# A change to a kernel

A Trainium2 kernel in raw Bass. Each change is traced through the code before it is run; then its result is given, and at the end why.

## The inputs

From the reference program:

~~~python
kernel_name = 'mk_xattn_ffn_d1_seqx_r8_34cb50'
~~~

The reference program's inputs, by name, type and shape:

~~~text
x: float32 [4, 256, 256]
ctx_1024: float32 [4, 256, 128]
L0_xattn_in_proj_w: float32 [256, 128]
L0_xattn_conv_w: float32 [256, 4]
L0_xattn_conv_b: float32 [256]
L0_xattn_x_proj_w: float32 [40, 256]
L0_xattn_dt_proj_w: float32 [256, 8]
L0_xattn_dt_proj_b: float32 [256]
L0_xattn_A_log: float32 [256, 16]
L0_xattn_D: float32 [256]
L0_ffn_gate_w: float32 [1024, 256]
L0_ffn_gate_b: float32 [1024]
L0_ffn_val_w: float32 [1024, 256]
L0_ffn_val_b: float32 [1024]
L0_ffn_out_w: float32 [256, 1024]
L0_ffn_out_b: float32 [256]
~~~

## The kernel

This version passes the check below. Parts that the changes do not touch are left out, as marked.

~~~python
from contextlib import ExitStack
import concourse.bass as bass
from concourse import mybir
F32 = mybir.dt.float32
BF16 = mybir.dt.bfloat16
I32 = mybir.dt.int32
ALU = mybir.AluOpType
ACT = mybir.ActivationFunctionType
AX = mybir.AxisListType
P = 128
B, L, DM, DI = 4, 256, 128, 256
G, BG = 2, 2
EH, LB = DI // P, L // P
NS, DR, TAPS = 16, 8, 4
GT = BG * LB
W = BG * L
HID = 4 * DI
HT = HID // P
BANK = 512
CH = HID // BANK
MAGIC = 12582912.0
RSQRT_SEED = float(0x5F3759DF)
# ... lines 23 to 38 stand in the diff
        order += [f"gate{g}{t}{c}" for t in range(GT) for c in range(CH)]
        order += [f"val{g}{t}{c}" for t in range(GT) for c in range(CH)]
        for t in range(GT):
            order += [f"gt{g}{t}{k}" for k in range(CH)] + [f"out{g}{t}"]
    return {name: (i % 2, i // 2) for i, name in enumerate(order)}
def block_program(nc, x, ctx, in_proj_w, conv_w, conv_b, x_proj_w, dt_proj_w, dt_proj_b, A_log, D,
# ... lines 45 to 47 left out
    with stack:
        def sb(name, shape, dt=F32):
            return stack.enter_context(nc.sbuf_tensor(name, shape, dt))
        def pb(name, shape, dt=F32):
            return stack.enter_context(nc.psum_tensor(name, shape, dt))
        def sem(name):
# ... lines 54 to 60 stand in the diff
        convw = sb("convw", [P, EH, TAPS])
        convb = sb("convb", [P, EH])
        xproj = sb("xproj", [DR + 2 * NS, DI])
        dtw = sb("dtw", [P, EH, DR])
# ... lines 65 to 68 left out
        gw = wstage[:, 0].rearrange("p (t d) -> p t d", t=HT)
        vw = wstage[:, 1].rearrange("p (t d) -> p t d", t=HT)
        ow = wstage[:, 2].rearrange("p (t h) -> p t h", t=EH)
        gbias = sb("gbias", [SPLIT, HID])
        vbias = sb("vbias", [SPLIT, HID])
        obias = sb("obias", [P, DI])
        wtap = sb("wtap", [P, TAPS, EH, DM])
# ... lines 76 to 101 stand in the diff
        xhat = sb("xhat", [P, B * LB, DI])
        szT = sb("szT", [P, G, GT, DI])
        wabs = sb("wabs", [P, 4])
        wgam = sb("wgam", [P, 4])
        wrec = sb("wrec", [P, 4])
        junk = xhat[:].rearrange("p t d -> p (t d)")
# ... lines 108 to 110 left out
        grow = sb("grow", [SPLIT, HID], BF16)
        vrow = sb("vrow", [SPLIT, HID], BF16)
        bpart = wtapT[:].rearrange("p k h e -> p (k h e)").bitcast(BF16)[0:SPLIT].rearrange("p (m n) -> p m n", m=2)
# ... lines 114 to 119 left out
        acol = sb("acol", [SPLIT, W], BF16)
        qT = sb("qT", [P, 2, W], BF16)
        gv = wstage[:, 0:2].rearrange("p a b -> p (a b)").rearrange("p (t h) -> p t h", t=GT)
# ... lines 123 to 130 stand in the diff
        s_x = [sem(f"x_loaded{g}") for g in range(G)]
        s_w, s_bias = sem("weights_loaded"), sem("biases_loaded")
        s_out = sem("out_stored")
        s_pool, s_dve, s_act = sem("pool_chain"), sem("dve_chain"), sem("act_chain")
        s_ident, s_const = sem("ident_ready"), sem("constants_ready")
        full = [sem(f"work_full{i}") for i in range(2)]
        read = [sem(f"work_read{i}") for i in range(2)]
        s_wtap = sem("wtap_ready")
        s_xhat = sem("xhat_ready")
        s_cparts = sem("cparts_ready")
        s_expln = sem("exp_and_ln_ready")
# ... lines 142 to 148 stand in the diff
        s_wst = sem("wstate_ready")
        s_ysum = sem("ysum_steps")
        s_gated = sem("ysum_read")
        s_wabs, s_wrec, s_wmag, s_wclip = (sem(n) for n in ("wabs_ready", "wrec_ready", "wmag_ready", "wclip_ready"))
        s_bpool, s_bact = sem("bias_pool_steps"), sem("bias_act_steps")
        s_x1, s_x1b = sem("x1_ready"), sem("x1b_ready")
        s_apart, s_q, s_deq = sem("apart_ready"), sem("q_ready"), sem("dequant_ready")
        s_gq = sem("gq_ready")
        s_fin = sem("fin_ready")
        block = stack.enter_context(nc.Block())
        def wait_full(eng, name):
            bank, k = TILE[name]
            eng.wait_ge(full[bank], k + 1)
            return work[bank]
        def release(ins, name):
            ins.then_inc(read[TILE[name][0]], 1)
        def wait_read(eng, name):
            bank, k = TILE[name]
# ... lines 167 to 174 stand in the diff
                sp.dma_start(ctx_in[:, g * GT:(g + 1) * GT], ctx_v[:, g * GT:(g + 1) * GT]).then_inc(s_ctx[g], 16)
            for g in range(G):
                sp.dma_start(x_in[:, g * GT:(g + 1) * GT], x_v[:, g * GT:(g + 1) * GT]).then_inc(s_x[g], 16)
            sp.dma_start(gw, gate_w.rearrange("(t p) d -> p t d", p=P)).then_inc(s_w, 16)
            sp.dma_start(vw, val_w.rearrange("(t p) d -> p t d", p=P)).then_inc(s_w, 16)
            sp.dma_start(ow, out_w.rearrange("(t p) d -> p t d", p=P)).then_inc(s_w, 16)
            row = lambda v, n: v.rearrange("(a n) -> a n", a=1).to_broadcast([n, v.shape[0]])
            sp.dma_start(gbias[:], row(gate_b, SPLIT)).then_inc(s_bias, 16)
            sp.dma_start(vbias[:], row(val_b, SPLIT)).then_inc(s_bias, 16)
            sp.dma_start(obias[:], row(out_b, P)).then_inc(s_bias, 16)
            out_v = out.rearrange("b (c p) d -> p (b c) d", p=P)
            for k in range(G * GT):
                sp.wait_ge(s_fin, k + 1)
                sp.dma_start(out_v[:, k], fin[:, k % GT]).then_inc(s_out, 16)
            sp.wait_ge(s_out, 16 * G * GT)
        @block.gpsimd
        def _(pool):
            done = [0]
            def link(ins):
                done[0] += 1
                ins.then_inc(s_pool, 1)
                pool.wait_ge(s_pool, done[0])
# ... lines 197 to 233 stand in the diff
                    v = w.rearrange("p a b -> p (a b)")
                    nc.gpsimd.tensor_scalar(v, v, MAGIC + 1.0, MAGIC - 1.0, ALU.min, ALU.max).then_inc(s_wclip, 1)
            def scale_biases():
                pool.wait_ge(s_bias, 48)
                pool.wait_ge(s_wrec, 1)
                for m, v in enumerate((gbias, vbias)):
                    nc.gpsimd.tensor_scalar(v[:], v[:], wrec[0:SPLIT, m:m + 1], 1.0,
                                            ALU.mult, ALU.mult).then_inc(s_bpool, 1)
            def bias_rest(k):
                for m, v in enumerate((gbias, vbias)):
                    pool.wait_ge(s_bact, 2 * k + m + 1)
                    nc.gpsimd.tensor_tensor(v[:], v[:], bpart[:, m], ALU.subtract).then_inc(s_bpool, 1)
            def residual(g):
# ... lines 247 to 250 left out
                    last = nc.gpsimd.tensor_tensor(x1b[:, t], x1[:, t], obias[:], ALU.add)
# ... lines 252 to 258 stand in the diff
                        clip_weights()
# ... lines 260 to 267 left out
        def _(act):
            done = [0]
            def link(ins):
# ... lines 271 to 276 stand in the diff
                             (dtb, dt_proj_b.rearrange("(h p) -> p h", p=P)),
                             (alog, A_log.rearrange("(h p) k -> p h k", p=P)),
                             (dskip, D.rearrange("(h p) -> p h", p=P))):
# ... lines 280 to 297 stand in the diff
                    release(nc.scalar.activation(u[:, g, eh], t[:], ACT.Silu, bias=convb[:, eh:eh + 1]), f"xc{g}{eh}")
            def projections(g):
                t = wait_full(act, f"proj{g}")
# ... lines 301 to 309 stand in the diff
                    act.wait_ge(s_du, EH * (g - 1) + eh + 1)
                nc.scalar.activation(mag[:, eh], t[:], ACT.Abs, bias=dtb[:, eh:eh + 1])
                release(nc.scalar.activation(pre[:, eh], t[:], ACT.Identity, bias=dtb[:, eh:eh + 1]), f"pre{g}{eh}")
            def exp_ln(g, eh):
# ... lines 314 to 323 stand in the diff
                release(nc.scalar.activation(szT[:, g, b * LB:(b + 1) * LB].rearrange("p c e -> p (c e)"), t[:],
                                             ACT.Silu), f"z{k}")
            def decays(i):
                g, j = divmod(i, UNITS)
# ... lines 328 to 351 stand in the diff
                if m < 2:
                    dst = (gwT, vwT)[m][:, k // 2, (k % 2) * BANK:(k % 2 + 1) * BANK]
# ... lines 354 to 367 stand in the diff
                release(nc.scalar.activation(acol[:], t[0:SPLIT, :], ACT.Copy), name)
                for k in range(2):
                    t = wait_full(act, f"q{g}{k}")
                    release(nc.scalar.activation(qT[:, :, k * 2 * P:(k + 1) * 2 * P],
                                                 t[:].rearrange("p (d t) -> p d t", d=2), ACT.Copy, bias=-MAGIC),
                            f"q{g}{k}")
            def ffn_silu(g, t, c):
# ... lines 375 to 378 left out
                release(nc.scalar.activation(gv[:, t, c * BANK:(c + 1) * BANK], bank[:], ACT.Silu,
                                             scale=gam[:, 2, t:t + 1]), name)
            def ffn_hidden(g, step):
                t, k = divmod(step, 3)
                if k == CH:
                    return
                name = f"gt{g}{t}{k}"
                bank = wait_full(act, name)
                release(nc.scalar.activation(gT[:, t % 2, 4 * k:4 * k + 4].rearrange("p h t -> p (h t)"), bank[:],
                                             ACT.Copy, bias=-MAGIC), name)
            act.wait_ge(s_small, 16 * 6)
            channels(0)
# ... lines 391 to 439 stand in the diff
            for k in range(12):
                ffn_hidden(1, k)
        @block.vector
        def _(dve):
            done = [0]
            def link(ins):
                done[0] += 1
                ins.then_inc(s_dve, 1)
                dve.wait_ge(s_dve, done[0])
# ... lines 449 to 460 left out
            def normalise(dst, src, tiles):
# ... lines 462 to 466 left out
                link(last)
                rsqrt(nv[:, 1, 0:tiles], mv[:, 0:tiles, 1], tiles)
                for t in range(tiles):
# ... lines 470 to 484 stand in the diff
            def split_c(g):
                wait_read(dve, f"proj{g}")
                dve.wait_ge(s_const, 1)
                link(nc.vector.tensor_copy(split_hi[:], proj[:]))
                nc.vector.tensor_copy(cparts[32:64, g], split_hi[32:64])
                link(nc.vector.tensor_tensor(proj[64:CROW], proj[64:CROW], split_hi[64:CROW], ALU.subtract))
                link(nc.vector.tensor_copy(split_mid[64:CROW], proj[64:CROW]))
                nc.vector.tensor_copy(cparts[64:96, g], split_mid[64:96])
                link(nc.vector.tensor_tensor(proj[96:CROW], proj[96:CROW], split_mid[96:CROW], ALU.subtract))
# ... lines 494 to 502 stand in the diff
                link(nc.vector.tensor_tensor(delta[:, g, eh], t, lnw[:, eh], ALU.add))
# ... lines 504 to 520 stand in the diff
                if g:
                    dve.wait_ge(s_x1b, g)
                for b in range(BG):
                    wait_read(dve, f"z{BG * g + b}")
                v = x1.rearrange("p t e -> p (t e)")
                ins = nc.vector.tensor_tensor(v, ysum[:].rearrange("p t e -> p (t e)"),
# ... lines 527 to 532 left out
            def weight_scales():
                t = wait_full(dve, "wsum")
                release(nc.vector.tensor_scalar(wgam[:, 0:3], t[:, 0:3], 1.0 / (DI * HID), FLOOR, ALU.mult, ALU.max),
                        "wsum")
                wait_read(dve, "wsum")
                nc.vector.reciprocal(wrec[:, 0:3], wgam[:, 0:3]).then_inc(s_wrec, 1)
# ... lines 539 to 542 left out
            def ffn_input(g):
# ... lines 544 to 552 left out
                for t in range(GT):
                    nc.vector.tensor_scalar(hn[:, t], hn[:, t], gam[:, 1, t:t + 1], MAGIC,
                                            ALU.mult, ALU.add).then_inc(s_q, 1)
# ... lines 556 to 564 left out
            def ffn_value(g, t, c):
                name = f"val{g}{t}{c}"
                bank = wait_full(dve, name)
                wait_read(dve, f"gate{g}{t}{c}")
                v = gv[:, t, c * BANK:(c + 1) * BANK]
                release(nc.vector.scalar_tensor_tensor(v, bank[:], gam[:, 3, t:t + 1], v, ALU.mult, ALU.mult), name)
            def ffn_quantise(g, t):
                wait_read(dve, f"val{g}{t}{CH - 1}")
# ... lines 573 to 577 left out
                nc.vector.tensor_scalar(gv[:, t], gv[:, t], gam[:, 6, t:t + 1], MAGIC,
                                        ALU.mult, ALU.add).then_inc(s_gq, 1)
            def ffn_output(g, t):
                name = f"out{g}{t}"
                bank = wait_full(dve, name)
                dve.wait_ge(s_x1b, g + 1)
                if g:
                    dve.wait_ge(s_out, 16 * (GT * (g - 1) + GT))
                ins = nc.vector.scalar_tensor_tensor(fin[:, t], bank[:, 0:DI], gam[:, 7, t:t + 1], x1b[:, t],
                                                     ALU.mult, ALU.add)
# ... lines 588 to 605 stand in the diff
                scan(UNITS + j)
                if j:
                    weigh(UNITS + j - 1)
                if j == 0:
                    gate_and_add(0)
                    ffn_input(0)
                if 13 <= j < 21:
                    t, c = divmod(j - 13, CH)
                    ffn_value(0, t, c)
                    if c == CH - 1:
                        ffn_quantise(0, t)
                if j >= 24 and (j - 24) % 3 == 0:
                    ffn_output(0, (j - 24) // 3)
            weigh(2 * UNITS - 1)
            ffn_output(0, 3)
            gate_and_add(1)
            ffn_input(1)
            for t in range(GT):
                for c in range(CH):
# ... lines 625 to 629 left out
        def _(pe):
            def work_tile(name):
                bank, k = TILE[name]
                if k:
                    pe.wait_ge(read[bank], k)
                return work[bank]
            def fill(ins, name):
                ins.then_inc(full[TILE[name][0]], 1)
# ... lines 638 to 653 stand in the diff
                    t = work_tile(name)
                for eh in range(EH):
                    pe.wait_ge(s_wtap, EH * k + eh + 1)
                    o = ((k % 2) * EH + eh) * P
# ... lines 658 to 670 stand in the diff
                    wait_read(pe, "conv1")
                wait_read(pe, f"ctx{g}")
# ... lines 673 to 679 left out
            def project(g):
                name = f"proj{g}"
                t = work_tile(name)
                if g == 0:
                    wait_read(pe, "xproj")
                for eh in range(EH):
                    wait_read(pe, f"xc{g}{eh}")
# ... lines 687 to 699 stand in the diff
                wait_read(pe, f"proj{g}")
                if g == 0:
                    wait_read(pe, "dtw")
                fill(nc.tensor.matmul(t[:], lhsT=dtwT[:, eh], rhs=proj[0:DR], start=True, stop=True), name)
            def gates(k):
                name = f"z{k}"
                t = work_tile(name)
                pe.wait_ge(s_xhat, 1)
                for sb_ in range(LB):
                    for lb in range(LB):
# ... lines 710 to 722 stand in the diff
                                            rhs=ident[:], start=start and k % LB == 0, stop=True,
                                            is_transpose=True, skip_group_check=True)
                return last
            def skips(g):
                if g:
                    pe.wait_ge(s_gated, g)
# ... lines 729 to 756 stand in the diff
                fill(nc.tensor.matmul(t[:, 0:3], lhsT=ones[:], rhs=wabs[:, 0:3], start=True, stop=True), "wsum")
            def weight_rows(m, k):
                name = f"w{'gvo'[m]}{k}"
                t = work_tile(name)
                pe.wait_ge(s_wclip, m + 1)
                for b in range(4):
                    if m < 2:
                        src = (gw, vw)[m][:, (k % 2) * 4 + b, (k // 2) * P:(k // 2 + 1) * P]
                    else:
                        src = ow[:, b % 2, (2 * k + b // 2) * P:(2 * k + b // 2 + 1) * P]
                    last = turn(t[:, b * P:(b + 1) * P], src)
                fill(last, name)
# ... lines 769 to 784 left out
            def ffn_product(g, t, c, kind):
                name = f"{kind}{g}{t}{c}"
                bank = work_tile(name)
                if t == 0 and c == 0 and kind == "gate":
                    wait_read(pe, f"q{g}1")
                    wait_read(pe, "wv3")
                    pe.wait_ge(s_bact, 6)
                wT, rows = (gwT, grow) if kind == "gate" else (vwT, vrow)
# ... lines 793 to 798 left out
            def ffn_hidden(g, t, k):
                name = f"gt{g}{t}{k}"
                bank = work_tile(name)
                pe.wait_ge(s_gq, GT * g + t + 1)
                for h in range(4):
                    last = turn(bank[:, h * P:(h + 1) * P], gv[:, t, (4 * k + h) * P:(4 * k + h + 1) * P])
                fill(last, name)
            def ffn_output(g, t):
                name = f"out{g}{t}"
                bank = work_tile(name)
                wait_read(pe, f"gt{g}{t}{CH - 1}")
                for h in range(HT):
                    last = nc.tensor.matmul(bank[:, 0:DI], lhsT=gT[:, t % 2, h], rhs=owT[:, h], start=h == 0,
                                            stop=h == HT - 1)
                fill(last, name)
            def ffn_step(g, j):
                if j == 2:
                    ffn_columns(g)
                if 4 <= j < 20:
                    kind = "gate" if j < 12 else "val"
                    t, c = divmod((j - 4) % 8, CH)
                    ffn_product(g, t, c, kind)
                if j >= 20:
                    t, k = divmod(j - 20, 3)
                    if k < 2:
                        ffn_hidden(g, t, k)
                    else:
                        ffn_output(g, t)
            convolve(0)
# ... lines 828 to 863 stand in the diff
_INS = ["x", "ctx_1024", "L0_xattn_in_proj_w", "L0_xattn_conv_w", "L0_xattn_conv_b", "L0_xattn_x_proj_w",
# ... lines 865 to 880 left out
~~~

## The check

Each version is built for the chip and then run in the instruction-level simulator with its race detector on. The run must end, and the outputs must be finite and agree with the reference within bounds. A version can fail by a data race, a semaphore race, a deadlock, NaN or inf, wrong values, a read of memory that it has not written, or a refusal by the build. The simulator fills memory that was never written with NaN and refuses most reads of bytes that still belong to an earlier tile.

## Change 1, to the kernel above

~~~diff
--- before.py
+++ after.py
@@ -23,16 +23,16 @@
 EPS = 1e-5
 FLOOR = 1e-5
 QMAX = 127.0
-ND = 11
+NDR = 3
 NST = 3
-NG = 4
+NWS = 4
 UNITS = NS * EH
-CROW = 112
+CROW = P
+BIAS_AT = (20, 21, 25, 26, 30, 31)
 SPLIT = 96
 def work_tiles():
-    order = ["xproj", "dtw", "conv0", "conv1", "ctx0", "ctx1", "xc00", "xc01", "proj0", "b0",
-             "pre00", "pre01", "xc10", "xc11", "z0", "z1", "z2", "z3", "du00", "du01",
-             "proj1", "b1", "pre10", "pre11", "du10", "du11", "wsum"]
+    order = ["ctx0", "conv0", "conv1", "xproj", "dtw", "xc00", "xc01", "proj0", "pre00", "pre01",
+             "ctx1", "xc10", "xc11", "z0", "z1", "z2", "z3", "proj1", "pre10", "pre11", "wsum"]
     order += [f"w{m}{k}" for m in "gvo" for k in range(4)]
     for g in range(G):
         order += [f"acol{g}", f"q{g}0", f"q{g}1"]
@@ -54,7 +54,8 @@
             return stack.enter_context(nc.semaphore(name))
         ident = sb("ident", [P, P])
         ones = sb("ones", [P, P])
-        sel = sb("sel", [CROW, NS, P], BF16)
+        pick = sb("pick", [CROW, 2 * NS], BF16)
+        sel = sb("sel", [CROW, 2 * NS, P], BF16)
         ctx_in = sb("ctx_in", [P, B * LB, DM])
         x_in = sb("x_in", [P, B * LB, DI])
         inproj = sb("inproj", [P, EH, DM])
@@ -76,26 +77,23 @@
         wtapT = sb("wtapT", [P, TAPS, EH, P])
         ctxT = sb("ctxT", [P, G, BG, L + TAPS - 1])
         xpM = sb("xpM", [P, EH, CROW])
-        xpB = sb("xpB", [P, EH, NS])
         dtwT = sb("dtwT", [DR, EH, P])
         u = sb("u", [P, G, EH, W])
         proj = sb("proj", [CROW, W])
         split_hi = sb("split_hi", [CROW, W], BF16)
         split_mid = sb("split_mid", [CROW, W], BF16)
         cparts = sb("cparts", [CROW, G, W], BF16)
-        bcol = sb("bcol", [P, G, GT, NS])
+        bsb = sb("bsb", [P, 2, W])
         pre = sb("pre", [P, 2, W])
         mag = sb("mag", [P, 2, W])
         lnw = sb("lnw", [P, 2, W])
         delta = sb("delta", [P, G, EH, W])
-        du = sb("du", [P, 2, W])
-        duL = sb("duL", [P, G, GT, DI])
+        du = sb("du", [P, G, EH, W])
         aneg = sb("aneg", [P, EH, NS])
         skip = sb("skip", [P, G, EH, W])
-        decay = sb("decay", [P, ND, W])
-        drive_l = sb("drive_l", [P, 2, GT, DI])
+        drive = sb("drive", [P, NDR, EH, W])
         state = sb("state", [P, NST, W])
-        wstate = sb("wstate", [P, NG, W])
+        wstate = sb("wstate", [P, NWS, W])
         stats = sb("stats", [P, B * LB, 6])
         mv = sb("mv", [P, B * LB, 2])
         nv = sb("nv", [P, 4, B * LB])
@@ -123,8 +121,9 @@
         gT = sb("gT", [P, 2, HT, P], BF16)
         fin = wtap[:].rearrange("p k h e -> p (k h e)").rearrange("p (t d) -> p t d", t=GT)
         work = [pb(f"work{i}", [P, BANK]) for i in range(2)]
-        drive = [pb(f"drive{i}", [P, BANK]) for i in range(2)]
-        cwide = [pb(f"cwide{i}", [P, BANK]) for i in range(2)]
+        decay = [pb(f"decay{i}", [P, BANK]) for i in range(2)]
+        bwide = pb("bwide", [P, BANK])
+        cwide = pb("cwide", [P, BANK])
         ysum = pb("ysum", [P, GT, DI])
         s_first, s_small = sem("in_proj_and_taps_loaded"), sem("small_inputs_loaded")
         s_ctx = [sem(f"ctx_loaded{g}") for g in range(G)]
@@ -142,7 +141,9 @@
         s_du = sem("du_ready")
         s_skip = sem("skip_ready")
         s_decay = sem("decay_ready")
-        s_drive_l = sem("drive_l_ready")
+        s_forget = sem("first_decays_zero")
+        s_sel = sem("selector_ready")
+        s_bwide, s_bsb = sem("bwide_ready"), sem("bsb_ready")
         s_drive = sem("drive_ready")
         s_scan = sem("scan_done")
         s_cwide = sem("cwide_ready")
@@ -167,8 +168,6 @@
             eng.wait_ge(read[bank], k + 1)
         @block.sync
         def _(sp):
-            sp.dma_start(inproj[:], in_proj_w.rearrange("(h p) d -> p h d", p=P)).then_inc(s_first, 16)
-            sp.dma_start(convw[:], conv_w.rearrange("(h p) k -> p h k", p=P)).then_inc(s_first, 16)
             ctx_v = ctx.rearrange("b (c p) d -> p (b c) d", p=P)
             x_v = x.rearrange("b (c p) d -> p (b c) d", p=P)
             for g in range(G):
@@ -197,37 +196,31 @@
             link(nc.gpsimd.memset(ident[:], 0.0))
             nc.gpsimd.affine_select(out=ident[:], in_=ident[:], compare_op=ALU.not_equal, fill=1.0, base=0,
                                     pattern=[[-1, P]], channel_multiplier=1).then_inc(s_ident, 1)
-            nc.gpsimd.memset(ones[:], 1.0)
             nc.gpsimd.memset(xpM[:], 0.0)
             nc.gpsimd.memset(ctxT[:, :, :, 0:TAPS - 1], 0.0)
+            link(nc.gpsimd.memset(pick[:], 0.0))
+            for j in range(1, 4):
+                link(nc.gpsimd.affine_select(out=pick[:], in_=pick[:], compare_op=ALU.not_equal, fill=1.0,
+                                             base=-32 * j, pattern=[[-1, 2 * NS]], channel_multiplier=1))
+            nc.gpsimd.memset(ones[:], 1.0)
             nc.gpsimd.memset(apart[:], 0.0)
-            nc.gpsimd.memset(cparts[:], 0.0)
-            nc.gpsimd.memset(decay[:].rearrange("p n (b l) -> p (n b) l", b=BG)[:, :, 0:1], 0.0)
-            link(nc.gpsimd.memset(sel[:], 0.0))
-            for j in range(1, 4):
-                last = nc.gpsimd.affine_select(out=sel[:], in_=sel[:], compare_op=ALU.not_equal, fill=1.0,
-                                               base=-32 * j, pattern=[[-1, NS], [0, P]], channel_multiplier=1)
-                if j < 3:
-                    link(last)
-            last.then_inc(s_const, 1)
-            pool.wait_ge(s_small, 16 * 6)
-            for g in range(G):
+            nc.gpsimd.memset(cparts[:], 0.0).then_inc(s_const, 1)
+            def skip_terms(g):
                 for eh in range(EH):
                     wait_read(pool, f"xc{g}{eh}")
                     nc.gpsimd.tensor_scalar(skip[:, g, eh], u[:, g, eh], dskip[:, eh:eh + 1], 1.0,
                                             ALU.mult, ALU.mult).then_inc(s_skip, 1)
-            def scan_drive(g, n):
-                i = g * NS + n
-                if n == 0:
-                    wait_read(pool, f"b{g}")
-                    wait_read(pool, f"du{g}0")
-                    wait_read(pool, f"du{g}1")
-                if i >= 2:
-                    pool.wait_ge(s_drive, EH * (i - 1))
-                for t in range(GT):
-                    last = nc.gpsimd.tensor_scalar(drive_l[:, i % 2, t], duL[:, g, t], bcol[:, g, t, n:n + 1],
-                                                   1.0, ALU.mult, ALU.mult)
-                last.then_inc(s_drive_l, 1)
+            pool.wait_ge(s_small, 16 * 6)
+            skip_terms(0)
+            def scan_drive(m):
+                if m % NS == 0:
+                    pool.wait_ge(s_du, EH * (m // NS + 1))
+                pool.wait_ge(s_bsb, m + 1)
+                if m >= NDR:
+                    pool.wait_ge(s_scan, EH * (m - NDR + 1))
+                nc.gpsimd.tensor_tensor(drive[:, m % NDR], du[:, m // NS],
+                                        bsb[:, m % 2].unsqueeze(1).to_broadcast([P, EH, W]),
+                                        ALU.mult).then_inc(s_drive, 1)
             def clip_weights():
                 for m, w in enumerate((gw, vw, ow)):
                     pool.wait_ge(s_wmag, m + 1)
@@ -252,7 +245,9 @@
                 last.then_inc(s_x1b, 1)
             for g in range(G):
                 for n in range(NS):
-                    scan_drive(g, n)
+                    scan_drive(g * NS + n)
+                    if g == 0 and n == 4:
+                        skip_terms(1)
                     if g == 0 and n == 8:
                         scale_biases()
                     if g == 0 and n == 9:
@@ -271,6 +266,8 @@
                 done[0] += 1
                 ins.then_inc(s_act, 1)
                 act.wait_ge(s_act, done[0])
+            act.dma_start(inproj[:], in_proj_w.rearrange("(h p) d -> p h d", p=P)).then_inc(s_first, 16)
+            act.dma_start(convw[:], conv_w.rearrange("(h p) k -> p h k", p=P)).then_inc(s_first, 16)
             for dst, src in ((xproj, x_proj_w),
                              (dtw, dt_proj_w.rearrange("(h p) k -> p h k", p=P)),
                              (convb, conv_b.rearrange("(h p) -> p h", p=P)),
@@ -280,18 +277,19 @@
                 with nc.allow_non_contiguous_dma(reason="a few hundred numbers"):
                     act.dma_start(dst[:], src).then_inc(s_small, 16)
             act.wait_ge(s_const, 1)
-            t = wait_full(act, "xproj")
-            v = t[:, 0:EH * 64].rearrange("p (h k) -> p h k", h=EH)
-            nc.scalar.activation(xpM[:, :, 0:DR], v[:, :, 0:DR], ACT.Copy)
-            for j in range(1, 4):
-                nc.scalar.activation(xpM[:, :, 32 * j:32 * j + NS], v[:, :, DR + NS:DR + 2 * NS], ACT.Copy)
-            release(nc.scalar.activation(xpB[:], v[:, :, DR:DR + NS], ACT.Copy), "xproj")
-            t = wait_full(act, "dtw")
-            release(nc.scalar.activation(dtwT[:], t[0:DR, 0:EH * P].rearrange("p (h e) -> p h e", h=EH), ACT.Copy), "dtw")
+            nc.scalar.activation(sel[:], pick[:].unsqueeze(2).to_broadcast([CROW, 2 * NS, P]),
+                                 ACT.Copy).then_inc(s_sel, 1)
             for k in range(2):
                 t = wait_full(act, f"conv{k}")
                 release(nc.scalar.activation(wtapT[:, 2 * k:2 * k + 2].rearrange("p k h e -> p (k h e)"), t[:],
                                              ACT.Copy), f"conv{k}")
+            t = wait_full(act, "xproj")
+            v = t[:, 0:EH * 64].rearrange("p (h k) -> p h k", h=EH)
+            for j in range(1, 4):
+                nc.scalar.activation(xpM[:, :, 32 * j:32 * j + 2 * NS], v[:, :, DR:DR + 2 * NS], ACT.Copy)
+            release(nc.scalar.activation(xpM[:, :, 0:DR], v[:, :, 0:DR], ACT.Copy), "xproj")
+            t = wait_full(act, "dtw")
+            release(nc.scalar.activation(dtwT[:], t[0:DR, 0:EH * P].rearrange("p (h e) -> p h e", h=EH), ACT.Copy), "dtw")
             def channels(g):
                 for eh in range(EH):
                     t = wait_full(act, f"xc{g}{eh}")
@@ -301,9 +299,6 @@
                 if g:
                     act.wait_ge(s_cparts, g)
                 release(nc.scalar.activation(proj[:], t[0:CROW, :], ACT.Copy), f"proj{g}")
-                t = wait_full(act, f"b{g}")
-                release(nc.scalar.activation(bcol[:, g].rearrange("p t n -> p (t n)"), t[:, 0:GT * NS], ACT.Copy),
-                        f"b{g}")
             def pre_delta(g, eh):
                 t = wait_full(act, f"pre{g}{eh}")
                 if g:
@@ -314,10 +309,11 @@
                 wait_read(act, f"pre{g}{eh}")
                 link(nc.scalar.activation(mag[:, eh], mag[:, eh], ACT.Exp, scale=-1.0))
                 nc.scalar.activation(lnw[:, eh], mag[:, eh], ACT.Ln, bias=1.0).then_inc(s_expln, 1)
-            def du_rows(g, eh):
-                t = wait_full(act, f"du{g}{eh}")
-                release(nc.scalar.activation(duL[:, g, :, eh * P:(eh + 1) * P],
-                                             t[:].rearrange("p (t e) -> p t e", t=GT), ACT.Copy), f"du{g}{eh}")
+            def spread_b(m):
+                act.wait_ge(s_bwide, m + 1)
+                if m >= 2:
+                    act.wait_ge(s_drive, m - 1)
+                nc.scalar.activation(bsb[:, m % 2], bwide[:], ACT.Copy).then_inc(s_bsb, 1)
             def gates(k):
                 t = wait_full(act, f"z{k}")
                 g, b = divmod(k, BG)
@@ -328,24 +324,25 @@
                 n, eh = divmod(j, EH)
                 if j < EH:
                     act.wait_ge(s_du, EH * g + eh + 1)
-                if i >= ND:
-                    act.wait_ge(s_scan, i - ND + 1)
-                v = decay[:, i % ND].rearrange("p (b l) -> p b l", b=BG)
+                if i == 0:
+                    act.wait_ge(s_forget, 1)
+                if i >= 2:
+                    act.wait_ge(s_scan, i - 1)
+                v = decay[i % 2][:].rearrange("p (b l) -> p b l", b=BG)
                 d = delta[:, g, eh].rearrange("p (b l) -> p b l", b=BG)
                 nc.scalar.activation(v[:, :, 1:L], d[:, :, 1:L], ACT.Exp,
                                      scale=aneg[:, eh, n:n + 1]).then_inc(s_decay, 1)
-            def weight_sums():
-                act.wait_ge(s_w, 48)
-                for m, w in enumerate((gw, vw, ow)):
-                    if m:
-                        act.wait_ge(s_wabs, m)
-                    nc.scalar.activation(junk[:], w.rearrange("p a b -> p (a b)"), ACT.Abs,
-                                         accum_out=wabs[:, m:m + 1]).then_inc(s_wabs, 1)
-            def weight_rounds():
+            def weight_sum(m):
+                if m == 0:
+                    act.wait_ge(s_w, 48)
+                else:
+                    act.wait_ge(s_wabs, m)
+                nc.scalar.activation(junk, (gw, vw, ow)[m].rearrange("p a b -> p (a b)"), ACT.Abs,
+                                     accum_out=wabs[:, m:m + 1]).then_inc(s_wabs, 1)
+            def weight_round(m):
                 act.wait_ge(s_wrec, 1)
-                for m, w in enumerate((gw, vw, ow)):
-                    v = w.rearrange("p a b -> p (a b)")
-                    nc.scalar.activation(v, v, ACT.Copy, bias=MAGIC, scale=wrec[:, m:m + 1]).then_inc(s_wmag, 1)
+                v = (gw, vw, ow)[m].rearrange("p a b -> p (a b)")
+                nc.scalar.activation(v, v, ACT.Copy, bias=MAGIC, scale=wrec[:, m:m + 1]).then_inc(s_wmag, 1)
             def weight_rows(m, k):
                 name = f"w{'gvo'[m]}{k}"
                 t = wait_full(act, name)
@@ -354,14 +351,14 @@
                 else:
                     dst = owT[:, 2 * k:2 * k + 2].rearrange("p h d -> p (h d)")
                 release(nc.scalar.activation(dst, t[:], ACT.Copy, bias=-MAGIC), name)
-            def bias_part(k):
-                for m, (v, rows) in enumerate(((gbias, grow), (vbias, vrow))):
-                    act.wait_ge(s_bpool, 2 * k + m + 1)
-                    r = slice(32 * k, 32 * k + 32)
-                    last = nc.scalar.activation(rows[r], v[r], ACT.Copy)
-                    if k < 2:
-                        last = nc.scalar.activation(bpart[:, m], v[:], ACT.Copy)
-                    last.then_inc(s_bact, 1)
+            def bias_part(k, m):
+                v, rows = ((gbias, grow), (vbias, vrow))[m]
+                act.wait_ge(s_bpool, 2 * k + m + 1)
+                r = slice(32 * k, 32 * k + 32)
+                last = nc.scalar.activation(rows[r], v[r], ACT.Copy)
+                if k < 2:
+                    last = nc.scalar.activation(bpart[:, m], v[:], ACT.Copy)
+                last.then_inc(s_bact, 1)
             def ffn_columns(g):
                 name = f"acol{g}"
                 t = wait_full(act, name)
@@ -391,49 +388,50 @@
             projections(0)
             pre_delta(0, 0)
             pre_delta(0, 1)
-            channels(1)
-            for k in range(B):
-                gates(k)
+            nc.scalar.preload_act_table_set("natural_log_exp_and_others")
             link(nc.scalar.activation(aneg[:], alog[:], ACT.Exp))
             link(nc.scalar.activation(aneg[:], aneg[:], ACT.Copy, scale=-1.0))
             exp_ln(0, 0)
             exp_ln(0, 1)
-            du_rows(0, 0)
-            du_rows(0, 1)
+            spread_b(0)
+            spread_b(1)
             for j in range(UNITS):
                 decays(j)
-                if j == 4:
-                    weight_sums()
+                if j % EH == 0:
+                    spread_b(j // EH + 2)
+                if j == 1:
+                    channels(1)
+                    for k in range(B):
+                        gates(k)
+                if j == 6:
+                    projections(1)
                 if j == 8:
-                    projections(1)
                     pre_delta(1, 0)
+                if j == 9:
                     exp_ln(1, 0)
-                if j == 9:
+                if j == 10:
                     pre_delta(1, 1)
+                if j == 11:
                     exp_ln(1, 1)
-                if j in (14, 15):
-                    du_rows(1, j - 14)
-                if j == 18:
-                    weight_rounds()
-                if j == 20:
-                    bias_part(0)
-                if j == 26:
-                    bias_part(1)
-                if j == 31:
-                    bias_part(2)
+                if j in (4, 5, 7):
+                    weight_sum(min(j - 4, 2))
+                if j in (15, 16, 17):
+                    weight_round(j - 15)
                 if 19 <= j < 31:
                     weight_rows((j - 19) // 4, (j - 19) % 4)
+                if j in BIAS_AT:
+                    bias_part(*divmod(BIAS_AT.index(j), 2))
             for j in range(UNITS):
                 decays(UNITS + j)
-                if j == 9:
+                if j % EH == 0 and UNITS + j < 2 * UNITS - 2 * EH:
+                    spread_b((UNITS + j) // EH + 2)
+                if j == 4:
                     ffn_columns(0)
-                if j == 14:
+                if j == 7:
                     for k in range(GT * CH):
                         ffn_silu(0, k // CH, k % CH)
-                if j >= 28:
-                    ffn_hidden(0, j - 28)
-            for k in range(4, 12):
-                ffn_hidden(0, k)
+                if j >= 20:
+                    ffn_hidden(0, j - 20)
             ffn_columns(1)
             for k in range(GT * CH):
                 ffn_silu(1, k // CH, k % CH)
@@ -470,15 +468,19 @@
                     last = nc.vector.tensor_scalar(dst[:, t], src[:, t], mv[:, t, 0:1], nv[:, 1, t:t + 1],
                                                    ALU.subtract, ALU.mult)
                 return last
+            for t in decay:
+                last = nc.vector.memset(t[:].rearrange("p (b l) -> p b l", b=BG)[:, :, 0:1], 0.0)
+            last.then_inc(s_forget, 1)
             dve.wait_ge(s_first, 32)
             for k in range(TAPS):
                 for eh in range(EH):
                     nc.vector.tensor_scalar(wtap[:, k, eh], inproj[:, eh], convw[:, eh, k:k + 1], None,
                                             ALU.mult).then_inc(s_wtap, 1)
-            for g in range(G):
+            def context(g):
                 t = wait_full(dve, f"ctx{g}")
                 release(nc.vector.tensor_copy(ctxT[:, g, :, TAPS - 1:],
                                               t[:].rearrange("p (b l) -> p b l", b=BG)), f"ctx{g}")
+            context(0)
             for g in range(G):
                 dve.wait_ge(s_x[g], 16)
             normalise(xhat, x_in, B * LB).then_inc(s_xhat, 1)
@@ -494,9 +496,7 @@
                 nc.vector.tensor_copy(cparts[96:CROW, g], proj[96:CROW]).then_inc(s_cparts, 1)
             def deltas(g, eh):
                 dve.wait_ge(s_expln, EH * g + eh + 1)
-                t = du[:, eh]
-                if g:
-                    wait_read(dve, f"du{g - 1}{eh}")
+                t = du[:, g, eh]
                 link(nc.vector.tensor_scalar(t, mag[:, eh], 1.0, -1.0, ALU.add, ALU.add))
                 link(nc.vector.tensor_tensor(t, t, mag[:, eh], ALU.subtract))
                 link(nc.vector.scalar_tensor_tensor(t, pre[:, eh], 0.0, t, ALU.max, ALU.subtract))
@@ -504,17 +504,17 @@
                 nc.vector.tensor_tensor(t, delta[:, g, eh], u[:, g, eh], ALU.mult).then_inc(s_du, 1)
             def scan(i):
                 dve.wait_ge(s_decay, i + 1)
-                dve.wait_ge(s_drive, i + 1)
+                dve.wait_ge(s_drive, i // EH + 1)
                 if i >= NST:
                     dve.wait_ge(s_wst, i - NST + 1)
-                nc.vector.tensor_tensor_scan(state[:, i % NST], decay[:, i % ND], drive[i % 2][:], 0.0,
+                nc.vector.tensor_tensor_scan(state[:, i % NST], decay[i % 2][:], drive[:, i // EH % NDR, i % EH], 0.0,
                                              ALU.mult, ALU.add).then_inc(s_scan, 1)
             def weigh(i):
                 dve.wait_ge(s_scan, i + 1)
                 dve.wait_ge(s_cwide, i // EH + 1)
-                if i >= NG:
-                    dve.wait_ge(s_ysum, i - NG + 1)
-                nc.vector.tensor_tensor(wstate[:, i % NG], state[:, i % NST], cwide[i // EH % 2][:],
+                if i >= NWS:
+                    dve.wait_ge(s_ysum, i - NWS + 1)
+                nc.vector.tensor_tensor(wstate[:, i % NWS], state[:, i % NST], cwide[:],
                                         ALU.mult).then_inc(s_wst, 1)
             def gate_and_add(g):
                 dve.wait_ge(s_ysum, UNITS * (g + 1))
@@ -588,18 +588,19 @@
                 ins.then_inc(s_fin, 1)
                 dve.wait_ge(s_fin, g * GT + t + 1)
                 release(nc.vector.tensor_copy(nv[:, 0, 0:1], nv[:, 0, 0:1]), name)
+            split_c(0)
             deltas(0, 0)
             deltas(0, 1)
-            split_c(0)
+            context(1)
             for j in range(UNITS):
                 scan(j)
                 if j:
                     weigh(j - 1)
-                if j in (8, 9):
-                    deltas(1, j - 8)
-                if j == 10:
+                if j == 8:
                     split_c(1)
-                if j == 13:
+                if j in (11, 13):
+                    deltas(1, (j - 11) // 2)
+                if j == 12:
                     weight_scales()
             weigh(UNITS - 1)
             for j in range(UNITS):
@@ -638,16 +639,15 @@
             def turn(dst, src, **flags):
                 return nc.tensor.matmul(dst, lhsT=src, rhs=ident[0:src.shape[0], 0:src.shape[0]], start=True,
                                         stop=True, is_transpose=True, **flags)
+            def context(g):
+                name = f"ctx{g}"
+                t = work_tile(name)
+                pe.wait_ge(s_ctx[g], 16)
+                for k in range(GT):
+                    last = turn(t[:, k * P:(k + 1) * P], ctx_in[:, g * GT + k])
+                fill(last, name)
             pe.wait_ge(s_ident, 1)
-            pe.wait_ge(s_small, 16 * 6)
-            t = work_tile("xproj")
-            for eh in range(EH):
-                last = turn(t[:, eh * 64:eh * 64 + DR + 2 * NS], xproj[:, eh * P:(eh + 1) * P])
-            fill(last, "xproj")
-            t = work_tile("dtw")
-            for eh in range(EH):
-                last = turn(t[0:DR, eh * P:(eh + 1) * P], dtw[:, eh])
-            fill(last, "dtw")
+            context(0)
             for k in range(TAPS):
                 name = f"conv{k // 2}"
                 if k % 2 == 0:
@@ -658,13 +658,15 @@
                     last = turn(t[:, o:o + P], wtap[:, k, eh])
                 if k % 2:
                     fill(last, name)
-            for g in range(G):
-                name = f"ctx{g}"
-                t = work_tile(name)
-                pe.wait_ge(s_ctx[g], 16)
-                for k in range(GT):
-                    last = turn(t[:, k * P:(k + 1) * P], ctx_in[:, g * GT + k])
-                fill(last, name)
+            pe.wait_ge(s_small, 16 * 6)
+            t = work_tile("xproj")
+            for eh in range(EH):
+                last = turn(t[:, eh * 64:eh * 64 + DR + 2 * NS], xproj[:, eh * P:(eh + 1) * P])
+            fill(last, "xproj")
+            t = work_tile("dtw")
+            for eh in range(EH):
+                last = turn(t[0:DR, eh * P:(eh + 1) * P], dtw[:, eh])
+            fill(last, "dtw")
             def convolve(g):
                 if g == 0:
                     pe.wait_ge(s_const, 1)
@@ -687,13 +689,6 @@
                     last = nc.tensor.matmul(t[0:CROW, :], lhsT=xpM[:, eh], rhs=u[:, g, eh], start=eh == 0,
                                             stop=eh == EH - 1)
                 fill(last, name)
-                name = f"b{g}"
-                t = work_tile(name)
-                for k in range(GT):
-                    for eh in range(EH):
-                        last = nc.tensor.matmul(t[:, k * NS:(k + 1) * NS], lhsT=u[:, g, eh, k * P:(k + 1) * P],
-                                                rhs=xpB[:, eh], start=eh == 0, stop=eh == EH - 1)
-                fill(last, name)
             def pre_delta(g, eh):
                 name = f"pre{g}{eh}"
                 t = work_tile(name)
@@ -710,13 +705,6 @@
                         o = lb * DI + sb_ * P
                         last = turn(t[:, o:o + P], xhat[:, k * LB + sb_, lb * P:(lb + 1) * P])
                 fill(last, name)
-            def du_rows(g, eh):
-                name = f"du{g}{eh}"
-                t = work_tile(name)
-                pe.wait_ge(s_du, EH * g + eh + 1)
-                for k in range(GT):
-                    last = turn(t[:, k * P:(k + 1) * P], du[:, eh, k * P:(k + 1) * P])
-                fill(last, name)
             def add_to_y(src, g, eh, start):
                 for k in range(GT):
                     last = nc.tensor.matmul(ysum[:, k, eh * P:(eh + 1) * P], lhsT=src[:, k * P:(k + 1) * P],
@@ -729,28 +717,34 @@
                 for eh in range(EH):
                     pe.wait_ge(s_skip, EH * g + eh + 1)
                     add_to_y(skip[:, g, eh], g, eh, eh == 0)
-            def drive_step(i):
-                g, j = divmod(i, UNITS)
-                n, eh = divmod(j, EH)
-                pe.wait_ge(s_drive_l, g * NS + n + 1)
-                if i >= 2:
-                    pe.wait_ge(s_scan, i - 1)
-                for k in range(GT):
-                    last = turn(drive[i % 2][:, k * P:(k + 1) * P],
-                                drive_l[:, (g * NS + n) % 2, k, eh * P:(eh + 1) * P])
-                last.then_inc(s_drive, 1)
-                if eh == 0:
-                    m = i // EH
-                    if n == 0:
-                        pe.wait_ge(s_cparts, g + 1)
-                    if m >= 2:
-                        pe.wait_ge(s_wst, EH * (m - 1))
-                    nc.tensor.matmul(cwide[m % 2][:], lhsT=sel[:, n], rhs=cparts[:, g], start=True,
-                                     stop=True).then_inc(s_cwide, 1)
+            def spread_b(m):
+                if m % NS == 0:
+                    pe.wait_ge(s_cparts, m // NS + 1)
+                if m == 0:
+                    pe.wait_ge(s_sel, 1)
+                if m:
+                    pe.wait_ge(s_bsb, m)
+                nc.tensor.matmul(bwide[:], lhsT=sel[:, m % NS], rhs=cparts[:, m // NS], start=True,
+                                 stop=True).then_inc(s_bwide, 1)
+            def spread_c(m):
+                if m:
+                    pe.wait_ge(s_wst, EH * m)
+                nc.tensor.matmul(cwide[:], lhsT=sel[:, NS + m % NS], rhs=cparts[:, m // NS], start=True,
+                                 stop=True).then_inc(s_cwide, 1)
             def sum_step(i):
                 g, j = divmod(i, UNITS)
                 pe.wait_ge(s_wst, i + 1)
-                add_to_y(wstate[:, i % NG], g, j % EH, False).then_inc(s_ysum, 1)
+                add_to_y(wstate[:, i % NWS], g, j % EH, False).then_inc(s_ysum, 1)
+            def scan_step(i):
+                m = i // EH
+                if i % EH == 0 and m + 2 < G * NS:
+                    spread_b(m + 2)
+                if i % EH == 0 and m:
+                    spread_c(m)
+                if i == UNITS + 1:
+                    skips(1)
+                if i:
+                    sum_step(i - 1)
             def weight_sum():
                 t = work_tile("wsum")
                 pe.wait_ge(s_wabs, 3)
@@ -828,36 +822,27 @@
             project(0)
             pre_delta(0, 0)
             pre_delta(0, 1)
+            context(1)
+            spread_b(0)
+            spread_c(0)
+            spread_b(1)
             convolve(1)
             for k in range(B):
                 gates(k)
-            du_rows(0, 0)
-            du_rows(0, 1)
             skips(0)
             for j in range(UNITS):
-                drive_step(j)
-                if j >= 2:
-                    sum_step(j - 2)
-                if j == 2:
+                scan_step(j)
+                if j == 4:
                     project(1)
-                if j in (3, 4):
-                    pre_delta(1, j - 3)
-                if j in (10, 11):
-                    du_rows(1, j - 10)
-                if j == 12:
+                if j in (6, 7):
+                    pre_delta(1, j - 6)
+                if j == 9:
                     weight_sum()
-                if 16 <= j < 28:
-                    weight_rows((j - 16) // 4, (j - 16) % 4)
-            drive_step(UNITS)
-            drive_step(UNITS + 1)
-            sum_step(UNITS - 2)
-            sum_step(UNITS - 1)
-            skips(1)
-            for j in range(2, UNITS):
-                drive_step(UNITS + j)
-                sum_step(UNITS + j - 2)
+                if 17 <= j < 29:
+                    weight_rows((j - 17) // 4, (j - 17) % 4)
+            for j in range(UNITS):
+                scan_step(UNITS + j)
                 ffn_step(0, j)
-            sum_step(2 * UNITS - 2)
             sum_step(2 * UNITS - 1)
             for j in range(2, UNITS):
                 ffn_step(1, j)
~~~

### Trace

1. The hunks, in the diff's order.
 - Constants: NDR=3, NWS=4, CROW=128. `work_tiles()` loses b*/du* and is reordered.
 - Buffers: `pick` is added and `sel` becomes [128,32,128]. `xpB`, `bcol`, `duL` and `drive_l` go. `bsb` is added, and `du` and `drive` are reshaped in SBUF.
 - PSUM: `decay` x2, `bwide`, `cwide`, `ysum`.
 - Semaphores: s_forget, s_sel, s_bwide and s_bsb are new; s_drive_l goes.
 - Sync: the first two loads move to ACT.
 - Pool: `pick` is built, `skip_terms`, and `scan_drive(m)` multiplies `du` by `bsb`.
 - ACT: `sel` copy, setup order, `spread_b`, `decays` into PSUM, and a new schedule in the loop.
 - DVE: decay memsets, `context`, scan/weigh indices, earlier `split_c`.
 - PE: `context`, setup order, `spread_b`, `spread_c`, `scan_step`, new schedule.

2. Space. In KiB per partition, removed: decay 22, drive_l 8, duL 8, bcol and xpB under 1. Added: drive 12, du +4, bsb 4, sel +4. SBUF shrinks. PSUM: work 2 banks, decay 2, bwide 1, cwide 1, ysum 4·256·4 bytes = 2 banks, which makes 8 of 8. It fits.

3. Operand legality. `tensor_tensor_scan` reads `decay` (PSUM) and `drive` (SBUF), and `weigh` reads `state` (SBUF) and `cwide` (PSUM). The Trainium skill's PSUM page allows a VectorE instruction one tensor input from PSUM, so both stand. Pool's `scan_drive` reads `du` and `bsb`, both SBUF, so the rule that GpSimd cannot touch PSUM is kept; ACT's `spread_b` does the PSUM read. `preload_act_table_set` is a builder call whose behaviour the printed lines do not show.

4. Selector and projected rows. `pick` is zeroed and then filled at p = 32j + n for j=1..3, n=0..31, each step linked. The later `cparts` memset raises s_const, and ACT waits for it before `sel`. PE's `spread_b(0)` waits `s_sel` 1. `xpM` columns 32j..32j+31 take B then C, so `sel[:, n]` selects B and `sel[:, NS+n]` selects C. `proj` rows 32, 64 and 96 onwards carry the hi, mid and low parts after `split_c`. Row 127 lies within CROW=128. The values hold.

5. First decay columns. Could the scan read column 0 unwritten? DVE memsets `[:, :, 0:1]` of both decay banks and raises s_forget, and `decays(0)` waits for it. ACT then writes only 1:L, so column 0 stays zero.

6. Tile positions, from (i % 2, i // 2) over the new list:
 - Indices: ctx0 0, conv0 1, conv1 2, xproj 3, dtw 4, xc00 5, xc01 6, proj0 7, pre00 8, pre01 9, ctx1 10, xc10 11, xc11 12, z0 13, z1 14.
 - Bank 1 in order: conv0, xproj, xc00, proj0, pre01, xc10, z0.
 - z0 is therefore (1, 6), and `work_tile("z0")` does `pe.wait_ge(read[1], 6)`. The sixth release on bank 1 is the one of xc10.

7. PE setup order against that list: ctx0, conv0, conv1, xproj, dtw, xc00, xc01, proj0, pre00, pre01, ctx1. All match. Releases: DVE `context(0)` for ctx0, and ACT for conv0, conv1, xproj, dtw, xc0*, proj0 and pre0*. None of these waits on anything later, so this stretch runs.

8. The middle of the setup. PE `spread_b(0)` waits s_cparts 1, which comes from DVE `split_c(0)` once proj0 is read; s_bwide becomes 1. `spread_c(0)` has no wait. `spread_b(1)` waits s_bsb 1: ACT's `spread_b(0)` waits s_bwide 1 and follows `exp_ln(0, 1)`, which needs only the pre0* reads. So s_bsb reaches 1, PE issues `spread_b(1)` and s_bwide becomes 2. ACT `spread_b(1)` passes and s_bsb becomes 2.

9. PE continues with `convolve(1)`. xc10 needs read[1] >= 5, met by pre01. It also waits for the ctx1 read, which DVE makes in `context(1)` after `deltas(0, 1)`; that needs s_expln 2, already given. xc11 is (0, 6) and needs read[0] >= 6, that is ctx0, conv1, dtw, xc01, pre00, ctx1: met. Both tiles are filled. PE then enters `gates(0)` and waits read[1] >= 6, the release of xc10.

10. Who releases xc10? ACT in `channels(1)`, by `release(... f"xc{g}{eh}")`. In the new ACT schedule this stands in the loop under `if j == 1:`. In the old one `channels(1)` came before the loop.

11. ACT's first loop trip, with j=0: `decays(0)` waits s_du 1 and s_forget 1 and passes. Then `if j % EH == 0: spread_b(j // EH + 2)` with EH=2 calls `spread_b(2)`, whose first line is `act.wait_ge(s_bwide, m + 1)`, i.e. 3. ACT's instruction stream is in order, so j=1 and `channels(1)` lie behind this wait.

12. Who gives s_bwide its third increment? Only PE's `spread_b` raises it. Calls before the loop: `spread_b(0)` and `spread_b(1)`. The third is `scan_step(0)`, by `if i % EH == 0 and m + 2 < G * NS: spread_b(m + 2)`. On PE this comes after `convolve(1)`, all four `gates(k)` and `skips(0)`.

13. The cycle: ACT at `spread_b(2)` needs s_bwide 3; PE gives it only after `gates(0)`; `gates(0)` needs read[1] 6; ACT gives it only in `channels(1)`, after `spread_b(2)`. Could another release raise read[1] to 6? Bank 1 is released once per tile, and the five earlier tiles are spent. No other engine reads xc10 with a release: Pool and PE only `wait_read` it. The TensorE queue's early LDWEIGHTS pull does not help, since the wait itself blocks the MATMULs in program order. No timing breaks this cycle.

14. What the others do meanwhile. Pool's `scan_drive(0)` and `(1)` run and raise s_drive to 2, then `scan_drive(2)` waits s_bsb 3. DVE does `scan(0)`, then `scan(1)` waits s_decay 2. All halt, and s_drive being raised does not help, because `spread_b(2)` waits s_bwide before its s_drive wait.

15. Earlier faults? `bwide` is rewritten only after s_bsb counts the ACT read, and `bsb` slot 2 % 2 waits s_drive 1. `du` has a slot per g. The moved loads on ACT keep s_first at 32 for DVE. `ones` and `apart` are used only after the halt. No race turns up before the cycle.

16. Weighing: space, operand legality, selector values and the early semaphores close. The ACT and PE cycle is certain on every schedule and is met at the first loop trip, before any output is stored. The run should stop with ACT on s_bwide >= 3 and PE on work_read1 >= 6: a deadlock.

Verdict before the run: it deadlocks (chance of passing: 3 in 100).

### Result

The version deadlocked.

~~~text
DeadlockException: Deadlock detected!
simulate(): machine quiescent with 6 timeline(s) still parked — deadlock:
  Core 0: ACT waits for PE, PE waits for ACT.
  Core 0: ACT is stuck at I-295 (EventSemaphore, just before kernel.py:316): bwide_ready (Sem127) is 2 and must be >= 3. PE I-1764 (Matmult, kernel.py:727) would add 1, but comes 28 instructions after I-1730, where PE is stuck; 29 more instructions would add to it.
  Core 0: PE is stuck at I-1730 (EventSemaphore, just before kernel.py:640): work_read1 (Sem117) is 5 and must be >= 6. ACT I-300 (Activation, kernel.py:296) would add 1, but comes 4 instructions after I-295, where ACT is stuck; 41 more instructions would add to it.
  Core 0: PL is stuck at I-116 (TensorTensor, kernel.py:221): bsb_ready (Sem128) is 2 and must be >= 3. ACT I-296 (Activation, kernel.py:316) would add 1, but comes 1 instruction after I-295, where ACT is stuck; 29 more instructions would add to it.
  Core 0: SP is stuck at I-63 (DMACopy, kernel.py:187): fin_ready (Sem147) is 0 and must be >= 1. DVE I-1402 (TensorScalarPtr, kernel.py:586) would add 1, but comes 330 instructions after I-781, where DVE is stuck; 7 more instructions would add to it.
  Core 0: DVE is stuck at I-781 (EventSemaphore, just before kernel.py:510): decay_ready (Sem124) is 1 and must be >= 2. ACT I-298 (Activation, kernel.py:333) would add 1, but comes 2 instructions after I-295, where ACT is stuck; 62 more instructions would add to it.
~~~

## Trying a fix

Step 13 found it: ACT at bwide_ready 2 of 3, PE at work_read1 5 of 6. A repair must issue PE's third spread first. The same slip recurs in the second loop: `ffn_columns(0)` follows `spread_b(20)`, and the eight-SiLU batch precedes `decays(40)`.

~~~diff
--- before.py
+++ after.py
@@ -426,5 +426,5 @@
                 if j % EH == 0 and UNITS + j < 2 * UNITS - 2 * EH:
                     spread_b((UNITS + j) // EH + 2)
-                if j == 4:
+                if j == 3:
                     ffn_columns(0)
                 if j == 7:
@@ -809,8 +809,9 @@
                 if j == 2:
                     ffn_columns(g)
-                if 4 <= j < 20:
-                    kind = "gate" if j < 12 else "val"
-                    t, c = divmod((j - 4) % 8, CH)
-                    ffn_product(g, t, c, kind)
+                if j == 6:
+                    for k in range(GT * CH):
+                        ffn_product(g, k // CH, k % CH, "gate")
+                if 12 <= j < 20:
+                    ffn_product(g, *divmod(j - 12, CH), "val")
                 if j >= 20:
                     t, k = divmod(j - 20, 3)
@@ -827,10 +828,11 @@
             spread_c(0)
             spread_b(1)
-            convolve(1)
-            for k in range(B):
-                gates(k)
             skips(0)
             for j in range(UNITS):
                 scan_step(j)
+                if j == 0:
+                    convolve(1)
+                    for k in range(B):
+                        gates(k)
                 if j == 4:
                     project(1)
~~~

`scan_step(0)` now gives the third bwide count before `gates(0)` waits. ACT's columns at 3 need no spread beyond PE's step 34. All gate products at 6 meet the SiLU batch at 7, so no scan step stands between them. Tile order and buffers are unchanged. The risk left is Pool's `bias_rest` placement, on left-out lines, against `BIAS_AT`: `spread_b(15)` at ACT's step 26 needs fourteen drives. Chance of passing: 72 in 100.

The patched version passed the check.

The run confirms that the three hunks together pass, on the simulator and not on a chip. The third, which puts `convolve(1)` and the gates behind `scan_step(0)`, cures the reported cycle. "A repair must issue PE's third spread first" is false: running ACT's `channels(1)` and `gates(k)` before `spread_b(2)` would also break that cycle. The `ffn_columns` hunk guesses at left-out PE lines, the gate-product hunk takes the wait in ACT's `ffn_silu` from left-out lines too, and no hunk was tested alone. Given up: `convolve(1)` and the gates before PE's scan loop, and gate products spread over steps 4 to 11.

## Why change 1 failed

The deciding rule comes from the code: on each of two in-order streams, the next increment that the other's wait needs lies behind its own wait. The `gates` wait also stood in the first kernel, but there ACT called `channels(1)` before its loop, so the release did not depend on a scan step. A chip would hang too; the Trainium skill's hang page names unsatisfiable semaphore waits as a cause.

The trace in hindsight. Steps 11 to 13 decided it, and step 14's stops for Pool and DVE match the message. Two statements are false, and neither bears on the verdict. Step 4 puts the hi, mid and low parts in `proj`, but `split_c` writes them to `cparts` (rows 32, 64 and 96 onwards), while `proj` keeps the full value in rows 32 to 63 and what remains after hi in rows 64 to 95. Step 1 says `drive` is reshaped in SBUF, but it was two PSUM tensors before and moves to SBUF. The failing run reported nothing before the cycle, which is as far as it bears on step 15. Step 3 left `preload_act_table_set` to unseen builder behaviour; the build accepted it here. Steps 4 and 15 speak of values and buffer reuse, some of them past the halt. The patched version runs those lines, in its own order, and passed. The trace stopped at the first cycle and did not examine the second loop for the same slip.

To carry over. When a block whose increments other engines wait for is moved later in one engine's order, check each wait that now stands before it: whether the engine that must satisfy that wait is itself held, directly or through another engine, on one of the increments that were moved.
